# A change to a kernel

A Trainium2 kernel in raw Bass. Each change is traced through the code before it is run; then its result is given, and at the end why.

## The kernel

This version passes the check below.

~~~python
from contextlib import ExitStack
import concourse.bass as bass
from concourse import mybir
F32 = mybir.dt.float32
I32 = mybir.dt.int32
ALU = mybir.AluOpType
ACT = mybir.ActivationFunctionType
P = 128
B, D = 512, 128
FIELDS = 26
VECS = FIELDS + 1
QUAD = 32
TILES = B // P
GROUP = P // QUAD
GROUPS = P // GROUP
STEPS = (VECS + GROUP - 1) // GROUP
COLS = STEPS * GROUP
FILL = 8
FILLS = GROUPS // FILL
N1, N2 = 512, 256
C1, C2 = N1 // P, N2 // P
BLOCKS = [list(range(k, min(k + 4, VECS))) for k in range(0, VECS, 4)]
HALF = 15
HALF_BLOCK = 4
def build(nc, x, ids, tables, w1_pairs, w1_dense, b1, w2, b2, w3, out):
    x_v = x.rearrange("(p t) d -> p t d", t=TILES)
    ids_v = ids.rearrange("(p t) f -> p t f", t=TILES)
    with ExitStack() as ctx:
        def sb(name, shape, dt=F32):
            return ctx.enter_context(nc.sbuf_tensor(name, shape, dt))
        def pb(name, shape):
            return ctx.enter_context(nc.psum_tensor(name, shape, F32))
        def sem(name):
            return ctx.enter_context(nc.semaphore(name))
        ident = sb("ident", [P, P])
        idx = sb("idx", [P, FIELDS], I32)
        rows = sb("rows", [P, VECS, D])
        xt = sb("xt", [D, P, QUAD])
        zt = sb("zt", [P, STEPS, P])
        w1p_sb = sb("w1p_sb", [P, STEPS, N1])
        w1d_sb = sb("w1d_sb", [P, N1])
        w2_sb = sb("w2_sb", [P, C1, N2])
        w3_sb = sb("w3_sb", [P, C2])
        b1_sb = sb("b1_sb", [P, C1])
        b2_sb = sb("b2_sb", [P, C2])
        h1 = sb("h1", [P, C1, P])
        h2 = sb("h2", [P, C2, P])
        y_sb = sb("y_sb", [P, TILES])
        tp = pb("tp", [P, 2, 4, P])
        gram = pb("gram", [P, 2, FILL, P])
        ps1 = pb("ps1", [P, C1, P])
        ps2 = pb("ps2", [P, 4, P])
        s_sp = sem("sp_cleared")
        s_pool = sem("pool_cleared")
        s_zero = sem("ident_zeroed")
        s_ident = sem("ident_ready")
        s_pad = sem("pads_zeroed")
        s_idx = [sem("idx_low_in"), sem("idx_high_in")]
        s_dense = sem("dense_in")
        s_rows = [sem(f"rows_in_{k}") for k in range(len(BLOCKS))]
        s_w1 = sem("w1_in")
        s_w2 = sem("w2_in")
        s_tr = [sem(f"transposed_{k}") for k in range(len(BLOCKS))]
        s_xt = sem("xt_ready")
        s_gram = sem("gram_ready")
        s_za = sem("z_copied_act")
        s_zv = sem("z_copied_dve")
        s_l1 = sem("layer1_ready")
        s_h1 = sem("h1_ready")
        s_l2 = sem("layer2_ready")
        s_h2 = sem("h2_ready")
        s_l3 = sem("layer3_ready")
        s_y = sem("y_ready")
        s_out = sem("out_written")
        block = ctx.enter_context(nc.Block())
        nb = len(BLOCKS)
        gathers = [16 * sum(p > 0 for p in blk) for blk in BLOCKS]
        def z_copies(eng, k, samples, done):
            for s in samples:
                for q in range(GROUP):
                    src = gram[QUAD * s:QUAD * s + QUAD, k % 2, :, s * COLS + q:(s + 1) * COLS:GROUP]
                    dst = zt[QUAD * q:QUAD * q + QUAD, :, GROUP * FILL * k + s:GROUP * FILL * (k + 1):GROUP]
                    dst = dst.rearrange("p j g -> p g j")
                    last = (eng.activation(dst, src, ACT.Copy) if done is s_za else eng.tensor_copy(dst, src))
            last.then_inc(done, 1)
        @block.sync
        def _(sp):
            with sp.Fori(0, TILES) as t:
                for k in range(HALF_BLOCK):
                    sp.wait_ge(s_tr[k], t + 1)
                sp.sem_inc(s_sp, 1)
                sp.dma_start(idx[:, 0:HALF], ids_v[:, bass.ds(t, 1), 0:HALF]).then_inc(s_idx[0], 16)
                sp.dma_start(rows[:, 0, :], x_v[:, bass.ds(t, 1), :]).then_inc(s_dense, 16)
                for k in range(HALF_BLOCK, nb):
                    sp.wait_ge(s_tr[k], t + 1)
                sp.sem_inc(s_sp, 1)
                sp.dma_start(idx[:, HALF:FIELDS], ids_v[:, bass.ds(t, 1), HALF:FIELDS]).then_inc(s_idx[1], 16)
            sp.wait_ge(s_y, TILES + 1)
            sp.dma_start(out.rearrange("(p t) o -> p (t o)", t=TILES), y_sb[:, :]).then_inc(s_out, 16)
            sp.wait_ge(s_out, 16)
        @block.gpsimd
        def _(pool):
            pool.memset(ident[:, :], 0.0).then_inc(s_zero, 1)
            pool.wait_ge(s_zero, 1)
            pool.affine_select(out=ident[:, :], in_=ident[:, :], compare_op=ALU.not_equal, fill=1.0,
                               base=0, pattern=[[-1, P]], channel_multiplier=1).then_inc(s_ident, 1)
            with pool.Fori(0, TILES) as t:
                for k, blk in enumerate(BLOCKS):
                    if k in (0, HALF_BLOCK):
                        pool.wait_ge(s_idx[k // HALF_BLOCK], 16 * t + 16)
                        for m in (range(HALF_BLOCK) if k == 0 else range(HALF_BLOCK, nb)):
                            pool.wait_ge(s_tr[m], t + 1)
                        pool.sem_inc(s_pool, 1)
                    for p in blk:
                        if p > 0:
                            f = p - 1
                            pool.indirect_dma_start(
                                rows[:, p, :], None, tables[f][:, :],
                                bass.IndirectOffsetOnAxis(ap=idx[:, f:f + 1], axis=0),
                            ).then_inc(s_rows[k], 16)
        @block.scalar
        def _(act):
            act.wait_ge(s_idx[0], 16)
            act.sem_inc(s_za, 1)
            act.sem_inc(s_h1, 1)
            act.sem_inc(s_y, 1)
            act.dma_start(w1p_sb[:, :, :], w1_pairs).then_inc(s_w1, 16)
            act.dma_start(w1d_sb[:, :], w1_dense).then_inc(s_w1, 16)
            act.dma_start(w2_sb[:, :, :], w2.rearrange("(c p) n -> p c n", p=P)).then_inc(s_w2, 16)
            act.dma_start(w3_sb[:, :], w3).then_inc(s_w2, 16)
            act.dma_start(b1_sb[:, :], b1).then_inc(s_w2, 16)
            act.dma_start(b2_sb[:, :], b2).then_inc(s_w2, 16)
            act.wait_ge(s_w2, 64)
            with act.Fori(0, TILES) as t:
                act.wait_ge(s_l1, t + 1)
                for k in range(FILLS):
                    act.wait_ge(s_gram, FILLS * t + (k + 2))
                    z_copies(act, k, (0, 1), s_za)
                act.wait_ge(s_l1, t + 2)
                for c in range(C1):
                    act.activation(h1[:, c, :], ps1[:, c, :], ACT.Relu, bias=b1_sb[:, c:c + 1]).then_inc(s_h1, 1)
                act.wait_ge(s_l2, t + 1)
                for c in range(C2):
                    act.activation(h2[:, c, :], ps2[:, c, :], ACT.Relu, bias=b2_sb[:, c:c + 1]).then_inc(s_h2, 1)
                act.wait_ge(s_l3, t + 1)
                act.activation(y_sb[:, bass.ds(t, 1)], ps2[:, C2, 0:1], ACT.Copy).then_inc(s_y, 1)
        @block.vector
        def _(dve):
            dve.sem_inc(s_xt, 1)
            dve.sem_inc(s_zv, 1)
            dve.memset(xt[:, :, VECS:QUAD], 0.0).then_inc(s_pad, 1)
            with dve.Fori(0, TILES) as t:
                dve.wait_ge(s_gram, FILLS * t + 1)
                for k, blk in enumerate(BLOCKS):
                    dve.wait_ge(s_tr[k], t + 2)
                    dve.tensor_copy(xt[:, :, blk[0]:blk[-1] + 1],
                                    tp[:, k % 2, 0:len(blk), :].rearrange("d f b -> d b f")).then_inc(s_xt, 1)
                dve.wait_ge(s_l1, t + 1)
                for k in range(FILLS):
                    dve.wait_ge(s_gram, FILLS * t + (k + 2))
                    z_copies(dve, k, (2, 3), s_zv)
        @block.tensor
        def _(pe):
            for k in range(nb):
                pe.sem_inc(s_tr[k], 1)
            pe.sem_inc(s_gram, 1)
            pe.sem_inc(s_l1, 1)
            pe.wait_ge(s_ident, 1)
            with pe.Fori(0, TILES) as t:
                for k, blk in enumerate(BLOCKS):
                    if k == 0:
                        pe.wait_ge(s_dense, 16 * t + 16)
                    pe.wait_ge(s_rows[k], gathers[k] * t + gathers[k])
                    if k < 2:
                        pe.wait_ge(s_xt, nb * t + 1)
                    else:
                        pe.wait_ge(s_xt, nb * t + k)
                    for i, p in enumerate(blk):
                        last = pe.transpose(tp[:, k % 2, i, :], rows[:, p, :], ident[:, :])
                    last.then_inc(s_tr[k], 1)
                pe.wait_ge(s_xt, nb * t + (nb + 1))
                pe.wait_ge(s_pad, 1)
                for k in range(FILLS):
                    prev = FILLS * t + (1 if k < 2 else k)
                    pe.wait_ge(s_za, prev)
                    pe.wait_ge(s_zv, prev)
                    for g in range(FILL):
                        b0 = (k * FILL + g) * GROUP
                        last = pe.matmul(
                            gram[:, k % 2, g, 0:GROUP * COLS].rearrange("p (s v) -> p s v", s=GROUP),
                            xt[:, b0:b0 + GROUP, :].rearrange("d s v -> d (s v)"),
                            xt[:, b0:b0 + GROUP, 0:COLS], start=True, stop=True)
                    last.then_inc(s_gram, 1)
                pe.wait_ge(s_w1, 32)
                pe.wait_ge(s_h1, C1 * t + 1)
                pe.wait_ge(s_za, FILLS * t + (FILLS + 1))
                pe.wait_ge(s_zv, FILLS * t + (FILLS + 1))
                for c in range(C1):
                    pe.matmul(ps1[:, c, :], w1d_sb[:, c * P:(c + 1) * P], xt[:, :, 0], start=True, stop=False)
                    for j in range(STEPS):
                        last = pe.matmul(ps1[:, c, :], w1p_sb[:, j, c * P:(c + 1) * P], zt[:, j, :],
                                         start=False, stop=j == STEPS - 1)
                last.then_inc(s_l1, 1)
                pe.wait_ge(s_w2, 64)
                pe.wait_ge(s_h1, C1 * t + (C1 + 1))
                pe.wait_ge(s_y, t + 1)
                for c in range(C2):
                    for j in range(C1):
                        last = pe.matmul(ps2[:, c, :], w2_sb[:, j, c * P:(c + 1) * P], h1[:, j, :],
                                         start=j == 0, stop=j == C1 - 1)
                last.then_inc(s_l2, 1)
                pe.wait_ge(s_h2, C2 * t + C2)
                for c in range(C2):
                    last = pe.matmul(ps2[:, C2, 0:1], h2[:, c, :], w3_sb[:, c:c + 1], start=c == 0, stop=c == C2 - 1)
                last.then_inc(s_l3, 1)
def pair_rows():
    feature = [FIELDS] + list(range(FIELDS))
    row = {}
    for i in range(VECS):
        for j in range(i + 1, VECS):
            row[i, j] = len(row)
    nothing = VECS * (VECS - 1) // 2 + D
    out = [[nothing] * STEPS for _ in range(P)]
    for q in range(GROUP):
        for a in range(VECS):
            for j in range(STEPS):
                b = GROUP * j + q
                if a < b < VECS:
                    out[QUAD * q + a][j] = row[min(feature[a], feature[b]), max(feature[a], feature[b])]
    return out
def kernel(**inputs):
    import numpy as np
    import concourse.bacc as bacc
    from concourse.bass_utils import run_bass_kernel_spmd as run
    nc = bacc.Bacc("TRN2", target_bir_lowering=False, num_devices=1)
    arrays = {}
    def give(name, a):
        arrays[name] = np.ascontiguousarray(a)
        return nc.dram_tensor(name, a.shape, mybir.dt.from_np(arrays[name].dtype), kind="ExternalInput").ap()
    w1 = np.asarray(inputs["W_top1"])
    padded = np.concatenate([w1, np.zeros((1, N1), w1.dtype)])
    args = [
        give("x", inputs["r_dense_x"]), give("ids", inputs["ids"]),
        [give(f"tbl_{f}", inputs[f"tbl_{f}"]) for f in range(FIELDS)],
        give("w1_pairs", padded[np.array(pair_rows())]),
        give("w1_dense", w1[-D:]),
        give("b1", np.asarray(inputs["b_top1"]).reshape(C1, P).T),
        give("w2", inputs["W_top2"]),
        give("b2", np.asarray(inputs["b_top2"]).reshape(C2, P).T),
        give("w3", np.asarray(inputs["W_top3"]).reshape(C2, P).T),
    ]
    out = nc.dram_tensor("y", (B, 1), F32, kind="ExternalOutput").ap()
    build(nc, *args, out)
    return run(nc, [arrays], core_ids=[0]).results[0]["y"]
~~~

## The check

Each version is built for the chip and then run in the instruction-level simulator with its race detector on. The run must end, and the outputs must be finite and agree with the reference within bounds. A version can fail by a data race, a semaphore race, a deadlock, NaN or inf, wrong values, a read of memory that it has not written, or a refusal by the build. The simulator fills memory that was never written with NaN and refuses most reads of bytes that still belong to an earlier tile.

## Change 1, to the kernel above

~~~diff
--- before.py
+++ after.py
@@ -2,6 +2,8 @@
 import concourse.bass as bass
 from concourse import mybir
 F32 = mybir.dt.float32
+BF16 = mybir.dt.bfloat16
+F16 = mybir.dt.float16
 I32 = mybir.dt.int32
 ALU = mybir.AluOpType
 ACT = mybir.ActivationFunctionType
@@ -11,18 +13,32 @@
 VECS = FIELDS + 1
 QUAD = 32
 TILES = B // P
+PICKED = [0, 5, 8, 12]
+SMALL = 1000
+ROWS_EACH = 8
+SP_ROWS = SMALL // ROWS_EACH
+PARTS = 3
+GATHERED = [f for f in range(FIELDS) if f not in PICKED]
+K = len(PICKED)
+ORDER = PICKED + [FIELDS] + GATHERED
+EARLY = 16
+E_BLOCKS = [list(range(k, min(k + 4, EARLY))) for k in range(K, EARLY, 4)]
+L_BLOCKS = [list(range(k, min(k + 4, VECS))) for k in range(EARLY, VECS, 4)]
+BLOCKS = E_BLOCKS + L_BLOCKS
+NE, NB = len(E_BLOCKS), len(BLOCKS)
+FIELD_CUT = ORDER[EARLY]
 GROUP = P // QUAD
 GROUPS = P // GROUP
-STEPS = (VECS + GROUP - 1) // GROUP
-COLS = STEPS * GROUP
-FILL = 8
-FILLS = GROUPS // FILL
+HOLDS = QUAD // EARLY
+E_STEPS = EARLY // (GROUP * HOLDS)
+L_STEPS = (VECS - EARLY + GROUP - 1) // GROUP
+STEPS = E_STEPS + L_STEPS
+FILL = 16
+HALVES = GROUPS // FILL
+FILLS = 2 * HALVES
 N1, N2 = 512, 256
 C1, C2 = N1 // P, N2 // P
-BLOCKS = [list(range(k, min(k + 4, VECS))) for k in range(0, VECS, 4)]
-HALF = 15
-HALF_BLOCK = 4
-def build(nc, x, ids, tables, w1_pairs, w1_dense, b1, w2, b2, w3, out):
+def build(nc, x, ids, picked_ids, picked_tables, tables, w1_pairs, w1_dense, b1, w2, b2, w3, out):
     x_v = x.rearrange("(p t) d -> p t d", t=TILES)
     ids_v = ids.rearrange("(p t) f -> p t f", t=TILES)
     with ExitStack() as ctx:
@@ -32,9 +48,17 @@
             return ctx.enter_context(nc.psum_tensor(name, shape, F32))
         def sem(name):
             return ctx.enter_context(nc.semaphore(name))
+        row_no = sb("row_no", [P, ROWS_EACH])
+        ids_all = sb("ids_all", [P, 2, B], I32)
+        ids_f = sb("ids_f", [P, 2, B], F16)
+        hot = sb("hot", [P, 2, ROWS_EACH, B], BF16)
+        tbl = sb("tbl", [P, 2, ROWS_EACH, D])
+        rest = sb("rest", [P, 2, ROWS_EACH, D])
+        part = sb("part", [P, 2, PARTS, ROWS_EACH, D], BF16)
+        found = sb("found", [D, K, B])
         ident = sb("ident", [P, P])
         idx = sb("idx", [P, FIELDS], I32)
-        rows = sb("rows", [P, VECS, D])
+        rows = sb("rows", [P, VECS - K, D])
         xt = sb("xt", [D, P, QUAD])
         zt = sb("zt", [P, STEPS, P])
         w1p_sb = sb("w1p_sb", [P, STEPS, N1])
@@ -47,21 +71,33 @@
         h2 = sb("h2", [P, C2, P])
         y_sb = sb("y_sb", [P, TILES])
         tp = pb("tp", [P, 2, 4, P])
-        gram = pb("gram", [P, 2, FILL, P])
+        gram = pb("gram", [P, 2, FILL, 64])
         ps1 = pb("ps1", [P, C1, P])
         ps2 = pb("ps2", [P, 4, P])
         s_sp = sem("sp_cleared")
         s_pool = sem("pool_cleared")
         s_zero = sem("ident_zeroed")
         s_ident = sem("ident_ready")
+        s_no = sem("row_no_ready")
         s_pad = sem("pads_zeroed")
+        s_ids = [sem(f"picked_ids_in_{i}") for i in range(2)]
+        s_tbl = [sem(f"picked_table_in_{i}") for i in range(2)]
+        s_idf = sem("ids_converted")
+        s_hi = sem("part_0_ready")
+        s_rest = sem("rest_ready")
+        s_mid = sem("part_1_ready")
+        s_lo = sem("part_2_ready")
+        s_hot = sem("one_hot_ready")
+        s_look = sem("looked_up")
+        s_found = sem("found_copied")
         s_idx = [sem("idx_low_in"), sem("idx_high_in")]
         s_dense = sem("dense_in")
-        s_rows = [sem(f"rows_in_{k}") for k in range(len(BLOCKS))]
+        s_rows = [sem(f"rows_in_{k}") for k in range(NB)]
         s_w1 = sem("w1_in")
         s_w2 = sem("w2_in")
-        s_tr = [sem(f"transposed_{k}") for k in range(len(BLOCKS))]
-        s_xt = sem("xt_ready")
+        s_tr = [sem(f"transposed_{k}") for k in range(NB)]
+        s_xt = sem("xt_blocks_ready")
+        s_xp = sem("xt_picked_ready")
         s_gram = sem("gram_ready")
         s_za = sem("z_copied_act")
         s_zv = sem("z_copied_dve")
@@ -73,69 +109,115 @@
         s_y = sem("y_ready")
         s_out = sem("out_written")
         block = ctx.enter_context(nc.Block())
-        nb = len(BLOCKS)
-        gathers = [16 * sum(p > 0 for p in blk) for blk in BLOCKS]
-        def z_copies(eng, k, samples, done):
-            for s in samples:
-                for q in range(GROUP):
-                    src = gram[QUAD * s:QUAD * s + QUAD, k % 2, :, s * COLS + q:(s + 1) * COLS:GROUP]
-                    dst = zt[QUAD * q:QUAD * q + QUAD, :, GROUP * FILL * k + s:GROUP * FILL * (k + 1):GROUP]
-                    dst = dst.rearrange("p j g -> p g j")
-                    last = (eng.activation(dst, src, ACT.Copy) if done is s_za else eng.tensor_copy(dst, src))
+        gathers = [16 * sum(ORDER[p] < FIELDS for p in blk) for blk in BLOCKS]
+        def z_copies(copy, f, samples, done):
+            b0 = GROUP * FILL * (f % HALVES)
+            early = f < HALVES
+            cols = EARLY if early else GROUP * L_STEPS
+            steps = slice(0, E_STEPS) if early else slice(E_STEPS, STEPS)
+            for half in (1, 0) if early else (0,):
+                height = EARLY if early and half == 0 else QUAD
+                for s in samples:
+                    for q in range(GROUP):
+                        first = s * cols + GROUP * half + q
+                        last = copy(
+                            zt[QUAD * q:QUAD * q + height, steps,
+                               b0 + s:b0 + GROUP * FILL:GROUP].rearrange("p j g -> p g j"),
+                            gram[QUAD * s:QUAD * s + height, f % 2, :,
+                                 first:(s + 1) * cols:GROUP * HOLDS if early else GROUP])
             last.then_inc(done, 1)
         @block.sync
         def _(sp):
-            with sp.Fori(0, TILES) as t:
-                for k in range(HALF_BLOCK):
+            def early_loads(t):
+                sp.dma_start(idx[:, 0:FIELD_CUT], ids_v[:, bass.ds(t, 1), 0:FIELD_CUT]).then_inc(s_idx[0], 16)
+                sp.dma_start(rows[:, 0, :], x_v[:, bass.ds(t, 1), :]).then_inc(s_dense, 16)
+            def late_loads(t):
+                sp.dma_start(idx[:, FIELD_CUT:], ids_v[:, bass.ds(t, 1), FIELD_CUT:]).then_inc(s_idx[1], 16)
+            early_loads(0)
+            late_loads(0)
+            for k in range(K):
+                if k >= 2:
+                    sp.wait_ge(s_hot, k - 1)
+                sp.dma_start(ids_all[:, k % 2, :],
+                             picked_ids[k:k + 1, :].to_broadcast([P, B])).then_inc(s_ids[k % 2], 16)
+                if k >= 2:
+                    sp.wait_ge(s_rest, k - 1)
+                sp.dma_start(tbl[0:SP_ROWS, k % 2],
+                             picked_tables[k].rearrange("(p c) d -> p c d", c=ROWS_EACH)).then_inc(s_tbl[k % 2], 16)
+            sp.dma_start(w1p_sb[:, :, :], w1_pairs).then_inc(s_w1, 16)
+            sp.dma_start(w1d_sb[:, :], w1_dense).then_inc(s_w1, 16)
+            sp.dma_start(w2_sb[:, :, :], w2.rearrange("(c p) n -> p c n", p=P)).then_inc(s_w2, 16)
+            sp.dma_start(w3_sb[:, :], w3).then_inc(s_w2, 16)
+            sp.dma_start(b1_sb[:, :], b1).then_inc(s_w2, 16)
+            sp.dma_start(b2_sb[:, :], b2).then_inc(s_w2, 16)
+            with sp.Fori(1, TILES) as t:
+                for k in range(NE):
                     sp.wait_ge(s_tr[k], t + 1)
                 sp.sem_inc(s_sp, 1)
-                sp.dma_start(idx[:, 0:HALF], ids_v[:, bass.ds(t, 1), 0:HALF]).then_inc(s_idx[0], 16)
-                sp.dma_start(rows[:, 0, :], x_v[:, bass.ds(t, 1), :]).then_inc(s_dense, 16)
-                for k in range(HALF_BLOCK, nb):
+                early_loads(t)
+                for k in range(NE, NB):
                     sp.wait_ge(s_tr[k], t + 1)
                 sp.sem_inc(s_sp, 1)
-                sp.dma_start(idx[:, HALF:FIELDS], ids_v[:, bass.ds(t, 1), HALF:FIELDS]).then_inc(s_idx[1], 16)
+                late_loads(t)
             sp.wait_ge(s_y, TILES + 1)
             sp.dma_start(out.rearrange("(p t) o -> p (t o)", t=TILES), y_sb[:, :]).then_inc(s_out, 16)
             sp.wait_ge(s_out, 16)
         @block.gpsimd
         def _(pool):
+            pool.iota(row_no[:, :], [[1, ROWS_EACH]], base=0, channel_multiplier=ROWS_EACH,
+                      allow_small_or_imprecise_dtypes=True).then_inc(s_no, 1)
             pool.memset(ident[:, :], 0.0).then_inc(s_zero, 1)
             pool.wait_ge(s_zero, 1)
             pool.affine_select(out=ident[:, :], in_=ident[:, :], compare_op=ALU.not_equal, fill=1.0,
                                base=0, pattern=[[-1, P]], channel_multiplier=1).then_inc(s_ident, 1)
             with pool.Fori(0, TILES) as t:
                 for k, blk in enumerate(BLOCKS):
-                    if k in (0, HALF_BLOCK):
-                        pool.wait_ge(s_idx[k // HALF_BLOCK], 16 * t + 16)
-                        for m in (range(HALF_BLOCK) if k == 0 else range(HALF_BLOCK, nb)):
+                    if k in (0, NE):
+                        pool.wait_ge(s_idx[k // NE], 16 * t + 16)
+                        for m in (range(NE) if k == 0 else range(NE, NB)):
                             pool.wait_ge(s_tr[m], t + 1)
                         pool.sem_inc(s_pool, 1)
                     for p in blk:
-                        if p > 0:
-                            f = p - 1
+                        f = ORDER[p]
+                        if f < FIELDS:
                             pool.indirect_dma_start(
-                                rows[:, p, :], None, tables[f][:, :],
+                                rows[:, p - K, :], None, tables[f][:, :],
                                 bass.IndirectOffsetOnAxis(ap=idx[:, f:f + 1], axis=0),
                             ).then_inc(s_rows[k], 16)
         @block.scalar
         def _(act):
-            act.wait_ge(s_idx[0], 16)
+            def copy(dst, src):
+                return act.activation(dst, src, ACT.Copy)
             act.sem_inc(s_za, 1)
             act.sem_inc(s_h1, 1)
             act.sem_inc(s_y, 1)
-            act.dma_start(w1p_sb[:, :, :], w1_pairs).then_inc(s_w1, 16)
-            act.dma_start(w1d_sb[:, :], w1_dense).then_inc(s_w1, 16)
-            act.dma_start(w2_sb[:, :, :], w2.rearrange("(c p) n -> p c n", p=P)).then_inc(s_w2, 16)
-            act.dma_start(w3_sb[:, :], w3).then_inc(s_w2, 16)
-            act.dma_start(b1_sb[:, :], b1).then_inc(s_w2, 16)
-            act.dma_start(b2_sb[:, :], b2).then_inc(s_w2, 16)
+            for k in range(K):
+                i = k % 2
+                act.wait_ge(s_ids[i], 16 * (k // 2 + 1))
+                copy(ids_f[:, i, :], ids_all[:, i, :]).then_inc(s_idf, 1)
+                act.wait_ge(s_tbl[i], 16 * (k // 2 + 1))
+                if k >= 2:
+                    act.wait_ge(s_look, k - 1)
+                copy(part[0:SP_ROWS, i, 0], tbl[0:SP_ROWS, i]).then_inc(s_hi, 1)
+                act.wait_ge(s_rest, k + 1)
+                copy(part[0:SP_ROWS, i, 1], rest[0:SP_ROWS, i]).then_inc(s_mid, 1)
+                if k >= 1:
+                    act.wait_ge(s_look, k)
+                    copy(found[:, k - 1, :], gram[:, (k - 1) % 2, 0:8, :].rearrange("d a b -> d (a b)")).then_inc(s_found, 1)
+            act.wait_ge(s_look, K)
+            copy(found[:, K - 1, :], gram[:, (K - 1) % 2, 0:8, :].rearrange("d a b -> d (a b)")).then_inc(s_found, 1)
+            act.wait_ge(s_found, K)
             act.wait_ge(s_w2, 64)
             with act.Fori(0, TILES) as t:
+                act.wait_ge(s_gram, FILLS * t + 1)
+                for half in range(HOLDS):
+                    last = copy(xt[:, :, half * EARLY:half * EARLY + K].rearrange("d b k -> d k b"),
+                                found[:, :, bass.ds(t * P, P)])
+                last.then_inc(s_xp, 1)
                 act.wait_ge(s_l1, t + 1)
-                for k in range(FILLS):
-                    act.wait_ge(s_gram, FILLS * t + (k + 2))
-                    z_copies(act, k, (0, 1), s_za)
+                for f in range(FILLS):
+                    act.wait_ge(s_gram, FILLS * t + (f + 2))
+                    z_copies(copy, f, (0, 1), s_za)
                 act.wait_ge(s_l1, t + 2)
                 for c in range(C1):
                     act.activation(h1[:, c, :], ps1[:, c, :], ACT.Relu, bias=b1_sb[:, c:c + 1]).then_inc(s_h1, 1)
@@ -143,65 +225,123 @@
                 for c in range(C2):
                     act.activation(h2[:, c, :], ps2[:, c, :], ACT.Relu, bias=b2_sb[:, c:c + 1]).then_inc(s_h2, 1)
                 act.wait_ge(s_l3, t + 1)
-                act.activation(y_sb[:, bass.ds(t, 1)], ps2[:, C2, 0:1], ACT.Copy).then_inc(s_y, 1)
+                copy(y_sb[:, bass.ds(t, 1)], ps2[:, C2, 0:1]).then_inc(s_y, 1)
         @block.vector
         def _(dve):
             dve.sem_inc(s_xt, 1)
             dve.sem_inc(s_zv, 1)
-            dve.memset(xt[:, :, VECS:QUAD], 0.0).then_inc(s_pad, 1)
+            dve.memset(xt[:, :, VECS:VECS + 1], 0.0).then_inc(s_pad, 1)
+            dve.wait_ge(s_no, 1)
+            for k in range(K):
+                i = k % 2
+                dve.wait_ge(s_idf, k + 1)
+                if k >= 2:
+                    dve.wait_ge(s_look, k - 1)
+                for c in range(ROWS_EACH):
+                    last = dve.tensor_scalar(hot[0:SP_ROWS, i, c, :], ids_f[0:SP_ROWS, i, :],
+                                             row_no[0:SP_ROWS, c:c + 1], None, ALU.is_equal)
+                last.then_inc(s_hot, 1)
+                dve.wait_ge(s_hi, k + 1)
+                dve.tensor_tensor(rest[0:SP_ROWS, i], tbl[0:SP_ROWS, i], part[0:SP_ROWS, i, 0],
+                                  ALU.subtract).then_inc(s_rest, 1)
+                dve.wait_ge(s_mid, k + 1)
+                dve.tensor_tensor(part[0:SP_ROWS, i, 2], rest[0:SP_ROWS, i], part[0:SP_ROWS, i, 1],
+                                  ALU.subtract).then_inc(s_lo, 1)
             with dve.Fori(0, TILES) as t:
+                def xt_block(k):
+                    dve.wait_ge(s_tr[k], t + 2)
+                    blk = BLOCKS[k]
+                    src = tp[:, k % 2, 0:len(blk), :].rearrange("d f b -> d b f")
+                    if k < NE:
+                        dst = xt[:, :, :].rearrange("d b (r v) -> d b r v", r=HOLDS)[:, :, :, blk[0]:blk[-1] + 1]
+                        src = src.unsqueeze(2).broadcast_to([D, P, HOLDS, len(blk)])
+                    else:
+                        dst = xt[:, :, blk[0]:blk[-1] + 1]
+                    dve.tensor_copy(dst, src).then_inc(s_xt, 1)
+                def z_fill(f):
+                    dve.wait_ge(s_gram, FILLS * t + (f + 2))
+                    z_copies(dve.tensor_copy, f, (2, 3), s_zv)
                 dve.wait_ge(s_gram, FILLS * t + 1)
-                for k, blk in enumerate(BLOCKS):
-                    dve.wait_ge(s_tr[k], t + 2)
-                    dve.tensor_copy(xt[:, :, blk[0]:blk[-1] + 1],
-                                    tp[:, k % 2, 0:len(blk), :].rearrange("d f b -> d b f")).then_inc(s_xt, 1)
+                for k in range(NE):
+                    xt_block(k)
                 dve.wait_ge(s_l1, t + 1)
-                for k in range(FILLS):
-                    dve.wait_ge(s_gram, FILLS * t + (k + 2))
-                    z_copies(dve, k, (2, 3), s_zv)
+                for f in range(HALVES):
+                    z_fill(f)
+                for k in range(NE, NB):
+                    xt_block(k)
+                for f in range(HALVES, FILLS):
+                    z_fill(f)
         @block.tensor
         def _(pe):
-            for k in range(nb):
+            for k in range(NB):
                 pe.sem_inc(s_tr[k], 1)
             pe.sem_inc(s_gram, 1)
             pe.sem_inc(s_l1, 1)
+            for k in range(K):
+                i = k % 2
+                pe.wait_ge(s_hot, k + 1)
+                if k >= 2:
+                    pe.wait_ge(s_found, k - 1)
+                for n, ready in enumerate((s_hi, s_mid, s_lo)):
+                    pe.wait_ge(ready, k + 1)
+                    for c in range(ROWS_EACH):
+                        last = pe.matmul(gram[:, i, 0:8, :].rearrange("d a b -> d (a b)"),
+                                         part[0:SP_ROWS, i, n, c, :], hot[0:SP_ROWS, i, c, :],
+                                         start=n == 0 and c == 0, stop=n == PARTS - 1 and c == ROWS_EACH - 1)
+                last.then_inc(s_look, 1)
             pe.wait_ge(s_ident, 1)
+            pe.wait_ge(s_found, K)
+            pe.wait_ge(s_pad, 1)
+            pe.wait_ge(s_w1, 32)
+            pe.wait_ge(s_w2, 64)
             with pe.Fori(0, TILES) as t:
-                for k, blk in enumerate(BLOCKS):
+                def transposes(k):
                     if k == 0:
                         pe.wait_ge(s_dense, 16 * t + 16)
                     pe.wait_ge(s_rows[k], gathers[k] * t + gathers[k])
-                    if k < 2:
-                        pe.wait_ge(s_xt, nb * t + 1)
-                    else:
-                        pe.wait_ge(s_xt, nb * t + k)
-                    for i, p in enumerate(blk):
-                        last = pe.transpose(tp[:, k % 2, i, :], rows[:, p, :], ident[:, :])
+                    pe.wait_ge(s_xt, NB * t + (1 if k < 2 else k))
+                    for i, p in enumerate(BLOCKS[k]):
+                        last = pe.transpose(tp[:, k % 2, i, :], rows[:, p - K, :], ident[:, :])
                     last.then_inc(s_tr[k], 1)
-                pe.wait_ge(s_xt, nb * t + (nb + 1))
-                pe.wait_ge(s_pad, 1)
-                for k in range(FILLS):
-                    prev = FILLS * t + (1 if k < 2 else k)
+                def products(f):
+                    prev = FILLS * t + (1 if f < 2 else f)
                     pe.wait_ge(s_za, prev)
                     pe.wait_ge(s_zv, prev)
+                    v0, v1 = (0, EARLY) if f < HALVES else (EARLY, EARLY + GROUP * L_STEPS)
                     for g in range(FILL):
-                        b0 = (k * FILL + g) * GROUP
+                        b0 = ((f % HALVES) * FILL + g) * GROUP
                         last = pe.matmul(
-                            gram[:, k % 2, g, 0:GROUP * COLS].rearrange("p (s v) -> p s v", s=GROUP),
+                            gram[:, f % 2, g, 0:GROUP * (v1 - v0)].rearrange("p (s v) -> p s v", s=GROUP),
                             xt[:, b0:b0 + GROUP, :].rearrange("d s v -> d (s v)"),
-                            xt[:, b0:b0 + GROUP, 0:COLS], start=True, stop=True)
+                            xt[:, b0:b0 + GROUP, v0:v1], start=True, stop=True)
                     last.then_inc(s_gram, 1)
-                pe.wait_ge(s_w1, 32)
+                def layer1(steps, first):
+                    for c in range(C1):
+                        if first:
+                            pe.matmul(ps1[:, c, :], w1d_sb[:, c * P:(c + 1) * P], xt[:, :, K],
+                                      start=c == 0, stop=False, skip_group_check=True)
+                        for j in steps:
+                            last = pe.matmul(ps1[:, c, :], w1p_sb[:, j, c * P:(c + 1) * P], zt[:, j, :],
+                                             start=False, stop=j == STEPS - 1, skip_group_check=True)
+                    return last
+                for k in range(NE):
+                    transposes(k)
+                pe.wait_ge(s_xt, NB * t + (NE + 1))
+                pe.wait_ge(s_xp, t + 1)
+                for f in range(HALVES):
+                    products(f)
+                for k in range(NE, NB):
+                    transposes(k)
                 pe.wait_ge(s_h1, C1 * t + 1)
+                pe.wait_ge(s_za, FILLS * t + (HALVES + 1))
+                pe.wait_ge(s_zv, FILLS * t + (HALVES + 1))
+                layer1(range(E_STEPS), True)
+                pe.wait_ge(s_xt, NB * t + (NB + 1))
+                for f in range(HALVES, FILLS):
+                    products(f)
                 pe.wait_ge(s_za, FILLS * t + (FILLS + 1))
                 pe.wait_ge(s_zv, FILLS * t + (FILLS + 1))
-                for c in range(C1):
-                    pe.matmul(ps1[:, c, :], w1d_sb[:, c * P:(c + 1) * P], xt[:, :, 0], start=True, stop=False)
-                    for j in range(STEPS):
-                        last = pe.matmul(ps1[:, c, :], w1p_sb[:, j, c * P:(c + 1) * P], zt[:, j, :],
-                                         start=False, stop=j == STEPS - 1)
-                last.then_inc(s_l1, 1)
-                pe.wait_ge(s_w2, 64)
+                layer1(range(E_STEPS, STEPS), False).then_inc(s_l1, 1)
                 pe.wait_ge(s_h1, C1 * t + (C1 + 1))
                 pe.wait_ge(s_y, t + 1)
                 for c in range(C2):
@@ -214,7 +354,6 @@
                     last = pe.matmul(ps2[:, C2, 0:1], h2[:, c, :], w3_sb[:, c:c + 1], start=c == 0, stop=c == C2 - 1)
                 last.then_inc(s_l3, 1)
 def pair_rows():
-    feature = [FIELDS] + list(range(FIELDS))
     row = {}
     for i in range(VECS):
         for j in range(i + 1, VECS):
@@ -222,11 +361,14 @@
     nothing = VECS * (VECS - 1) // 2 + D
     out = [[nothing] * STEPS for _ in range(P)]
     for q in range(GROUP):
-        for a in range(VECS):
+        for r in range(QUAD):
             for j in range(STEPS):
-                b = GROUP * j + q
+                if j < E_STEPS:
+                    a, b = r % EARLY, GROUP * (HOLDS * j + r // EARLY) + q
+                else:
+                    a, b = r, EARLY + GROUP * (j - E_STEPS) + q
                 if a < b < VECS:
-                    out[QUAD * q + a][j] = row[min(feature[a], feature[b]), max(feature[a], feature[b])]
+                    out[QUAD * q + r][j] = row[min(ORDER[a], ORDER[b]), max(ORDER[a], ORDER[b])]
     return out
 def kernel(**inputs):
     import numpy as np
@@ -239,9 +381,12 @@
         return nc.dram_tensor(name, a.shape, mybir.dt.from_np(arrays[name].dtype), kind="ExternalInput").ap()
     w1 = np.asarray(inputs["W_top1"])
     padded = np.concatenate([w1, np.zeros((1, N1), w1.dtype)])
+    ids = np.asarray(inputs["ids"])
     args = [
-        give("x", inputs["r_dense_x"]), give("ids", inputs["ids"]),
-        [give(f"tbl_{f}", inputs[f"tbl_{f}"]) for f in range(FIELDS)],
+        give("x", inputs["r_dense_x"]), give("ids", ids),
+        give("picked_ids", ids.reshape(P, TILES, FIELDS)[:, :, PICKED].transpose(2, 1, 0).reshape(K, B)),
+        give("picked_tables", np.stack([np.asarray(inputs[f"tbl_{f}"]) for f in PICKED])),
+        {f: give(f"tbl_{f}", inputs[f"tbl_{f}"]) for f in GATHERED},
         give("w1_pairs", padded[np.array(pair_rows())]),
         give("w1_dense", w1[-D:]),
         give("b1", np.asarray(inputs["b_top1"]).reshape(C1, P).T),
~~~

### Trace

1. The hunks, in order.
- Constants: PICKED=[0,5,8,12], K=4, ORDER, EARLY=16, E_BLOCKS and L_BLOCKS (3+3, NB=6), E_STEPS=2, L_STEPS=3, STEPS=5, HALVES=2, FILLS=4.
- Buffers: row_no, ids_all, ids_f, hot, tbl, rest, part, found added; rows shrinks to 23 slots; gram becomes [P,2,16,64].
- Semaphores: s_no, s_ids, s_tbl, s_idf, s_hi, s_rest, s_mid, s_lo, s_hot, s_look, s_found, s_xp.
- z_copies: early and late forms.
- SP: tile 0 peeled, picked tables loaded, weights moved here.
- Pool: iota; gathers by ORDER.
- ACT, DVE, PE: lookup prologue; loop split into early and late halves.
- Host: pair_rows, picked_ids, picked_tables, tables as a dict.

2. Space. PSUM: tp 2 banks, gram 2·16·64·4 = 8192 bytes = 4 banks, ps1 1, ps2 1, in all 8. SBUF: the new buffers add about 59 KB to small tensors; the total is near 110 KB, far below the limit. Each gram half is two banks; a 64-column group is 256 bytes, so no product crosses a bank. The lookup output `gram[:, i, 0:8, :]` is 512 fp32, exactly one bank.

3. Indices. ORDER[4]=26 (dense) and ORDER[16]=15, so FIELD_CUT=15. Early gathered fields are 1 to 14, all inside `idx[:, 0:15]`; late ones are 15 to 25. `rows[:, p - K]` gives slots 0 to 22, with dense at 0, where SP writes x. `gathers` is 48,64,64,64,64,48, matching the gathers issued. picked_ids lands at t·128+p, which is what `found[:, :, bass.ds(t * P, P)]` reads.

4. Lookup values. row_no[p,c]=8p+c matches `"(p c) d -> p c d"`. Ids below 1000 are exact in fp16. The split hi, mid, lo in bf16 covers fp32's 24 bits, and 24 matmuls accumulate in fp32 with one start. The table sizes are not printed; SMALL=1000 is taken as given.

5. Prologue reuse. Can SP at k=2 overwrite ids_all[0] early? `sp.wait_ge(s_hot, k - 1)` needs hot 0, which needed s_idf 1, so the ACT read is over. ids_f[0] at k=2 follows that DMA, hence follows hot 0. tbl[0] waits s_rest≥1, which comes after s_hi. part[0] waits s_look≥1 on both ACT and DVE, and PE's look 0 had waited s_lo. DVE's read of its own rest is separated by s_mid, which ACT gives only after s_rest. gram[0] at k=2 waits s_found≥1. Each picked DMA semaphore has one transfer in flight. All close.

6. Prologue deadlock. ACT k=1 waits s_rest≥2, then s_look≥1; PE's look 0 needs only k=0 parts. ACT k=2 needs s_ids[0]=32 and s_tbl[0]=32, issued after s_hot≥1 and s_rest≥1. PE k=2 needs s_found≥1, from ACT's k=1. k=3 repeats, and ACT's tail drains look 4. `act.wait_ge(s_found, K)` also orders its own reads of found. No cycle.

7. SP's peeled tile. For t=1 it waits s_tr[0..2]≥2, meaning tile 0 transposed, hence the idx reads are done and s_idx[0]=16 was consumed. t=3 waits 4. Pool at t=0 waits s_tr≥1, met by PE's initial increments. No mixed increments.

8. xt contents. Early layout: two copies of vectors 0 to 15. ACT writes 0:4 and 16:20; DVE's `(r v)` form writes 4:16 and 20:32. All 32 columns are written before the first product, since PE waits `s_xt` at NB·t+4 and `s_xp` at t+1. Does shrinking the memset to column 27 leave NaN in 28 to 31? Block [12..15] with r=1 fills 28 to 31, so no. Late blocks write 16 to 26; columns 27 to 31 keep finite early vectors, and pair_rows gives them the zero row because a<b<27 fails.

9. xt hazards. DVE late writes follow z_fill(0) and z_fill(1), so s_gram≥4t+3: both early products have read the copies. layer1's `xt[:, :, K]` reads column 4, untouched by the late blocks. At t+1 ACT and DVE wait s_gram≥4t+5; the dense matmuls of tile t were issued before the late products, and the Trainium skill's TensorE page states matmuls start and complete in program order. Closed.

10. Loop counts. s_xt starts at 1. At t=0: transposes 0,1 wait 1; 2 waits 2; 3 waits 3; 4 waits 4; 5 waits 5, which is block 3 copied. DVE copies block 3 after its early z fills, needing s_gram 3 and s_l1 1, both met before PE's transpose 5. Products f=2 wait 2 and f=3 wait 3 on s_za and s_zv. At t=3: f=0 waits 13 = 1+12. Layer 1 early waits 4t+3; late waits 4t+5. No cycle.

11. z geometry. Early: columns s·16+4·half+q with step 8, so b=4(2j+half)+q; half 1 covers 32 rows, then half 0 overwrites rows 0 to 15. This matches r//16 in pair_rows. Late: s·12+q, step 4, three values. Shapes [height,16,2] and [32,16,3] agree. Starts are at multiples of 32. ACT reads quadrants 0,1 and DVE quadrants 2,3, so no bank-quadrant collision.

12. The half-0 copy overwrites bytes of the half-1 copy with no wait between. Is this an unordered write pair? Both are on one engine, eight instructions apart, and no engine reads between. The TensorE page says ACT and DVE queues are strict FIFO. The Vector page's warning concerns a read after a write, and its stated stale window disappears with one intervening op. Two different engines never write the same bytes: samples differ by residue mod 4. This leans to ordered, though the Trainium skill does not state that write pairs land in order for these engines.

13. ps1. `start=c == 0` clears the bits of the whole bank on all quadrants once; c=1..3 find clear bits and overwrite, and later steps accumulate. The Trainium skill's PSUM page describes exactly this idiom for disjoint columns. Between the halves PE writes gram only, other banks.

14. Operand legality. The stationary and moving lookup operands are both bf16 on 125 partitions; the DVE scalar is fp32 [125,1]; mixed fp32 and bf16 inputs are converted; Pool's iota writes SBUF. DVE's broadcast source has three free dims with a zero step. No PSUM operand on Pool and no DMA to PSUM.

15. Weighing. Values, counts and orders close everywhere. The riskiest new access is the overlapping zt write of step 12, which in-order issue on one engine and the absence of a read between appear to close; the layer-1 bits close by `start=c == 0`. The forecast is a pass, with a reported race on zt as the main residual.

Verdict before the run: it passes the check (chance of passing: 73 in 100).

### Result

The version failed with a data race.

~~~text
RaceCondition: Single-core race (core 0)
WRITE(zt) without proper synchronization with prior op WRITE(zt) which is DVE instruction #45, but this WRITE is only synchronized with DVE instructions through #44.
Prior Instruction I-427 : DVE TensorCopy wait:S[gram_ready]>=R[DVE_tmp_424] out=[dt.float32@zt_set+2:[[640, 32], [4, 16], [128, 2]]] in=[dt.float32@gram_set+131108:[[2048, 32], [64, 16], [8, 2]]] 
Current Instruction I-435 : DVE TensorCopy out=[dt.float32@zt_set+2:[[640, 16], [4, 16], [128, 2]]] in=[dt.float32@gram_set+131104:[[2048, 16], [64, 16], [8, 2]]] 
~~~

## Trying a fix

I-427 and I-435 are DVE copies from `z_copies` with f=0, s=2, q=0. Source offsets 131108 and 131104 differ by `GROUP * half`, so I-427 is half 1 with 32 rows and I-435 half 0 with 16. Both write `zt+2`, steps 0 and 1, rows 0 to 15. Eight copies form each pass, and no wait follows the `s_gram` wait, so I-435 is ordered only through #44, not #45. Step 12 took in-order issue for ordered writes; `for half in (1, 0)` set this off. ACT runs the same loop with samples 0 and 1, and `done` comes only after both passes. The wide pass must complete before the narrow one on each engine. Simply dropping rows 0 to 15 from the wide copy would start it at partition 16, off the quadrant boundary.

~~~diff
--- before.py
+++ after.py
@@ -102,4 +102,6 @@
         s_za = sem("z_copied_act")
         s_zv = sem("z_copied_dve")
+        s_wa = sem("z_wide_act")
+        s_wv = sem("z_wide_dve")
         s_l1 = sem("layer1_ready")
         s_h1 = sem("h1_ready")
@@ -111,5 +113,5 @@
         block = ctx.enter_context(nc.Block())
         gathers = [16 * sum(ORDER[p] < FIELDS for p in blk) for blk in BLOCKS]
-        def z_copies(copy, f, samples, done):
+        def z_copies(eng, copy, f, samples, done, wide, count):
             b0 = GROUP * FILL * (f % HALVES)
             early = f < HALVES
@@ -118,4 +120,7 @@
             for half in (1, 0) if early else (0,):
                 height = EARLY if early and half == 0 else QUAD
+                if early and half == 0:
+                    last.then_inc(wide, 1)
+                    eng.wait_ge(wide, count)
                 for s in samples:
                     for q in range(GROUP):
@@ -218,5 +223,5 @@
                 for f in range(FILLS):
                     act.wait_ge(s_gram, FILLS * t + (f + 2))
-                    z_copies(copy, f, (0, 1), s_za)
+                    z_copies(act, copy, f, (0, 1), s_za, s_wa, HALVES * t + (f + 1))
                 act.wait_ge(s_l1, t + 2)
                 for c in range(C1):
@@ -261,5 +266,5 @@
                 def z_fill(f):
                     dve.wait_ge(s_gram, FILLS * t + (f + 2))
-                    z_copies(dve.tensor_copy, f, (2, 3), s_zv)
+                    z_copies(dve, dve.tensor_copy, f, (2, 3), s_zv, s_wv, HALVES * t + (f + 1))
                 dve.wait_ge(s_gram, FILLS * t + 1)
                 for k in range(NE):
~~~

Each engine now waits for its eighth wide copy before the first narrow one, so #45 is covered, on ACT as well. Each new semaphore rises once per early fill, twice a tile, matching `HALVES * t + (f + 1)` from zero; each later increment follows the preceding wait. No engine waits on another anew, so no cycle appears. The remaining risk is a fault hidden in later phases, such as the split accumulation in `ps1`. Chance of passing: 85 in 100.

The patched version passed the check.

The pass confirms that the counts of `s_wa` and `s_wv` close; the patched version was not run on a chip. The patch cures the fault by giving the overlapping writes a completion order. One wait on each engine orders all eight pairs of an early fill at once. For the DVE pairs it may state only an order that the chip already keeps, as told below. Within a tile the late copies overlap no other copy and need no such wait.

## Why change 1 failed

The race detector decides the case: I-427 and I-435 write the same bytes of `zt`, and no semaphore orders the second DVE write after the first. The old `z_copies` gave each copy its own bytes within a fill.

On a chip the DVE pair looks safe (not run). Successive copies change their output quadrant, and the Trainium skill's VectorE page models such an instruction as held until every earlier one finishes. The checker gives no credit for that. ACT makes the same kind of overlap; its page settles nothing there.

The trace in hindsight. Step 12 found the exact pair, then closed it wrongly. It leaned on "The TensorE page says ACT and DVE queues are strict FIFO" and on the distance: "eight instructions apart, and no engine reads between". The VectorE page's intervening-op remark, which the step also used, reports a measured read-after-write; it is not a checker rule.

The starting kernel gave a hint: it already puts `pool.wait_ge(s_zero, 1)` between two instructions of one engine.

Step 15 called the overlap the riskiest access, yet forecast a pass; its "Values, counts and orders close everywhere" is false for the order of that pair. The patched version, which changes only that order, passed, so the run found no second fault. The counts of 23 row slots, 8 PSUM banks and about 59 KB of new SBUF hold.

To carry over. When a change makes one DVE or ACT instruction rewrite bytes that an earlier one on that engine wrote, look for a semaphore incremented by the first, or by a later compute instruction of that engine as in the repair, and waited on before the second, by that engine itself or through a chain of other engines' waits, or for an explicit drain of that engine between the two. The late `xt` copies show such a chain: they rewrite columns that early DVE copies wrote, and are ordered by `s_xt`, which PE waits on, and then by PE's `s_gram`, which DVE waits on. FIFO issue and intervening copies did not satisfy this race detector for the DVE pair; the printed message names no ACT pair.
